# Later issue of the image-tile loads and output stores in the SP queue's step schedule

A Trainium2 kernel in raw Bass, reviewed for correctness before it was run.

## The reference

~~~python
import numpy as np
import jax
import jax.numpy as jnp
def _softmax(x, axis=-1):
    return jax.nn.softmax(x, axis=axis)
def _gelu(x):
    return jax.nn.gelu(x, approximate=True)
def _silu(x):
    return jax.nn.silu(x)
def _sigmoid(x):
    return jax.nn.sigmoid(x)
def _layernorm(x, axis=-1, eps=1e-05):
    m = jnp.mean(x, axis=axis, keepdims=True)
    v = jnp.var(x, axis=axis, keepdims=True)
    return (x - m) / jnp.sqrt(v + eps)
def _scatter_add(tgt, idx, src, axis=0):
    return tgt.at[idx].add(src)
def _segment_sum(src, seg, n):
    return jax.ops.segment_sum(src, seg, n)
kernel_name = 'mk_vit_tower_d1_tok_img768_r4_ec43dc'
def setup_inputs(seed: int=0):
    np.random.seed(seed)
    _w = jnp.asarray
    def _rec_inputs():
        import jax
        import jax.numpy as jnp
        _rk = jax.random.key(seed)
        x = -0.000147625 + 0.999875 * jax.random.normal(jax.random.fold_in(_rk, 1), (128, 12, 224, 224), jnp.float32)
        return x
    x = _rec_inputs()
    def _L0_tok_setup():
        import jax, jax.numpy as jnp
        import numpy as np
        IMG = 224
        PATCH = 16
        EMBED = 192
        C = 12
        B = 64
        key = jax.random.key(seed)
        k1, k2 = jax.random.split(key)
        x = jax.random.normal(k1, (B, C, IMG, IMG), dtype=jnp.float32)
        channel_weights = jax.random.normal(k2, (C, EMBED), dtype=jnp.float32)
        return {'x': x, 'channel_weights': channel_weights}
    _L0_tok_all = _L0_tok_setup()
    _L0_tok_in = {k: v for k, v in _L0_tok_all.items() if k in ('channel_weights',)}
    del _L0_tok_all
    def _L0_attn_setup():
        import jax, jax.numpy as jnp
        import numpy as np
        B, N, C = (64, 80, 192)
        NUM_HEADS = 12
        LENS_Z = 64
        SCALE = (C // NUM_HEADS) ** (-0.5)
        key = jax.random.key(seed)
        k1, k2, k3 = jax.random.split(key, 3)
        x = jax.random.normal(k1, (B, N, C), dtype=jnp.float32)
        proj_w = jax.random.normal(k2, (C, C), dtype=jnp.float32) * 0.02
        proj_b = jax.random.normal(k3, (C,), dtype=jnp.float32) * 0.02
        return {'x': x, 'proj_w': proj_w, 'proj_b': proj_b}
    _L0_attn_all = _L0_attn_setup()
    _L0_attn_in = {k: v for k, v in _L0_attn_all.items() if k in ('proj_w', 'proj_b')}
    del _L0_attn_all
    def _L0_ffn_setup():
        import jax, jax.numpy as jnp
        import numpy as np
        from jax import lax
        DIM = 192
        INTER = 128
        E = 8
        G = 4
        TOPK_G = 2
        TOPK = 2
        ROUTE_SCALE = 1.0
        def _gate(x2, gate_weight, gate_bias):
            T = x2.shape[0]
            scores = jax.nn.sigmoid(x2 @ gate_weight.T)
            s = scores + gate_bias
            sv = s.reshape(T, G, E // G)
            top2, _ = lax.top_k(sv, 2)
            group_scores = top2.sum(-1)
            _, gidx = lax.top_k(group_scores, TOPK_G)
            gmask = jnp.zeros((T, G), bool).at[jnp.arange(T)[:, None], gidx].set(True)
            masked = jnp.where(gmask[:, :, None], sv, -jnp.inf).reshape(T, E)
            _, idx = lax.top_k(masked, TOPK)
            w = jnp.take_along_axis(scores, idx, axis=1)
            w = w / (w.sum(-1, keepdims=True) + 1e-06) * ROUTE_SCALE
            return (w, idx)
        key = jax.random.key(seed)
        ks = jax.random.split(key, 9)
        s = 1.0 / np.sqrt(DIM)
        si = 1.0 / np.sqrt(INTER)
        return {'x': jax.random.normal(ks[0], (4, 1024, DIM), jnp.float32), 'gate_weight': jax.random.uniform(ks[1], (E, DIM), jnp.float32, -s, s), 'gate_bias': jnp.zeros((E,), jnp.float32), 'w1': jax.random.uniform(ks[2], (E, INTER, DIM), jnp.float32, -s, s), 'w2': jax.random.uniform(ks[3], (E, DIM, INTER), jnp.float32, -si, si), 'w3': jax.random.uniform(ks[4], (E, INTER, DIM), jnp.float32, -s, s), 'sw1': jax.random.uniform(ks[5], (INTER, DIM), jnp.float32, -s, s), 'sw2': jax.random.uniform(ks[6], (DIM, INTER), jnp.float32, -si, si), 'sw3': jax.random.uniform(ks[7], (INTER, DIM), jnp.float32, -s, s)}
    _L0_ffn_all = _L0_ffn_setup()
    _L0_ffn_in = {k: v for k, v in _L0_ffn_all.items() if k in ('gate_weight', 'gate_bias', 'w1', 'w2', 'w3', 'sw1', 'sw2', 'sw3')}
    del _L0_ffn_all
    return {'x': x, 'L0_tok_channel_weights': _L0_tok_in['channel_weights'], 'L0_attn_proj_w': _L0_attn_in['proj_w'], 'L0_attn_proj_b': _L0_attn_in['proj_b'], 'L0_ffn_gate_weight': _L0_ffn_in['gate_weight'], 'L0_ffn_gate_bias': _L0_ffn_in['gate_bias'], 'L0_ffn_w1': _L0_ffn_in['w1'], 'L0_ffn_w2': _L0_ffn_in['w2'], 'L0_ffn_w3': _L0_ffn_in['w3'], 'L0_ffn_sw1': _L0_ffn_in['sw1'], 'L0_ffn_sw2': _L0_ffn_in['sw2'], 'L0_ffn_sw3': _L0_ffn_in['sw3']}
def reference(x, L0_tok_channel_weights, L0_attn_proj_w, L0_attn_proj_b, L0_ffn_gate_weight, L0_ffn_gate_bias, L0_ffn_w1, L0_ffn_w2, L0_ffn_w3, L0_ffn_sw1, L0_ffn_sw2, L0_ffn_sw3):
    import jax
    import jax.numpy as jnp
    def _L0_tok_ref(x, channel_weights):
        import jax, jax.numpy as jnp
        import numpy as np
        IMG = 224
        PATCH = 16
        EMBED = 192
        C = 12
        B = 64
        Bb, Cc, H, W = x.shape
        K = PATCH
        n = H // K
        pooled = x.reshape(Bb, Cc, n, K, n, K).sum(axis=(3, 5))
        out = jnp.einsum('bcij,ce->bije', pooled, channel_weights)
        return out.reshape(Bb, n * n, EMBED)
    def _L0_attn_ref(x, proj_w, proj_b):
        import jax, jax.numpy as jnp
        import numpy as np
        B, N, C = (64, 80, 192)
        NUM_HEADS = 12
        LENS_Z = 64
        SCALE = (C // NUM_HEADS) ** (-0.5)
        q = x[:, :LENS_Z]
        k = x[:, LENS_Z:]
        v = k
        attn = jnp.einsum('bqc,bkc->bqk', q, k) * SCALE
        attn = jax.nn.softmax(attn, axis=-1)
        out = jnp.einsum('bqk,bkc->bqc', attn, v)
        out = jnp.transpose(out, (0, 2, 1)).reshape(out.shape[0], -1, C)
        out = out @ proj_w.T + proj_b
        return jnp.concatenate([out, k], axis=1)
    def _L0_ffn_ref(x, gate_weight, gate_bias, w1, w2, w3, sw1, sw2, sw3):
        import jax, jax.numpy as jnp
        import numpy as np
        from jax import lax
        DIM = 192
        INTER = 128
        E = 8
        G = 4
        TOPK_G = 2
        TOPK = 2
        ROUTE_SCALE = 1.0
        def _gate(x2, gate_weight, gate_bias):
            T = x2.shape[0]
            scores = jax.nn.sigmoid(x2 @ gate_weight.T)
            s = scores + gate_bias
            sv = s.reshape(T, G, E // G)
            top2, _ = lax.top_k(sv, 2)
            group_scores = top2.sum(-1)
            _, gidx = lax.top_k(group_scores, TOPK_G)
            gmask = jnp.zeros((T, G), bool).at[jnp.arange(T)[:, None], gidx].set(True)
            masked = jnp.where(gmask[:, :, None], sv, -jnp.inf).reshape(T, E)
            _, idx = lax.top_k(masked, TOPK)
            w = jnp.take_along_axis(scores, idx, axis=1)
            w = w / (w.sum(-1, keepdims=True) + 1e-06) * ROUTE_SCALE
            return (w, idx)
        B, S, D = x.shape
        x2 = x.reshape(-1, D)
        T = x2.shape[0]
        weights, indices = _gate(x2, gate_weight, gate_bias)
        cw = jnp.zeros((T, E), x.dtype).at[jnp.arange(T)[:, None], indices].add(weights)
        h1 = jnp.einsum('td,eid->tei', x2, w1)
        h3 = jnp.einsum('td,eid->tei', x2, w3)
        h = jax.nn.silu(h1) * h3
        y = jnp.einsum('tei,edi,te->td', h, w2, cw)
        z = jax.nn.silu(x2 @ sw1.T) * (x2 @ sw3.T) @ sw2.T
        return (y + z).reshape(B, S, D)
    h = _L0_tok_ref(x, L0_tok_channel_weights)
    h = h + _L0_attn_ref(_layernorm(h, axis=-1), L0_attn_proj_w, L0_attn_proj_b)
    h = h + _L0_ffn_ref(_layernorm(h, axis=-1), L0_ffn_gate_weight, L0_ffn_gate_bias, L0_ffn_w1, L0_ffn_w2, L0_ffn_w3, L0_ffn_sw1, L0_ffn_sw2, L0_ffn_sw3)
    return h
_drawn_inputs = setup_inputs
def setup_inputs(seed=0):
    import zlib
    import numpy as np
    out = dict(_drawn_inputs(seed))
    spreads = {'L0_ffn_gate_bias': (0.0, 0.8)}
    factors = {'L0_attn_proj_w': 8.0,
     'L0_attn_proj_b': 46.313,
     'L0_ffn_gate_weight': 8.0,
     'L0_ffn_w1': 8.0,
     'L0_ffn_w2': 8.0,
     'L0_ffn_w3': 8.0,
     'L0_ffn_sw1': 8.0,
     'L0_ffn_sw2': 8.0,
     'L0_ffn_sw3': 8.0}
    for name, (base, spread) in spreads.items():
        noise = np.random.default_rng([zlib.crc32(name.encode()), seed]).standard_normal(out[name].shape)
        drawn = base * np.exp(spread * noise) if base else spread * noise
        out[name] = jnp.asarray(drawn.astype(out[name].dtype))
    for name, factor in factors.items():
        out[name] = (out[name] * factor).astype(out[name].dtype)
    return out
~~~

## The kernel before

This version passed the check below.

Parts that the change does not touch are left out, as marked.

~~~python
import concourse.bass as bass
from concourse import mybir
from concourse.alu_op_type import AluOpType as ALU
from contextlib import ExitStack
F32 = mybir.dt.float32
BF16 = mybir.dt.bfloat16
F32R = mybir.dt.float32r
ACT = mybir.ActivationFunctionType
AX = mybir.AxisListType
NB, CH, IMG, PATCH = 128, 12, 224, 16
NP = IMG // PATCH
TOK, NQ, D = NP * NP, 64, 192
NK = TOK - NQ
NE, INTER = 8, 128
EX = NE + 1
EPS = 1e-5
GB = 16
NG = NB // GB
CG = 3
HALF = NP // 2
HT = HALF * NP
UNITS = 2 * GB
UC, XC = CH + 2, CH
SPL = 3
ROW = IMG * PATCH
TILES = CG * HALF
SLOTS = 2
CHUNKS = [(True, 0, 512), (True, 512, 512), (False, 0, 512), (False, 2048, 64)]
CHUNKS += [(False, 512 * i, 512) for i in (1, 2, 3)]
TT = [(n + 127) // 128 for _, _, n in CHUNKS]
QCH = 2
EVAC = [sum((t + 1) // 2 for t in TT[QCH:c + 1]) for c in range(len(TT))]
KPAD = 2176
NCH = len(CHUNKS)
STEPS = NCH * EX
GT = 8 + 17
CWCOL = 1024 + GB * NK
SHARE = {"dve": [(0, 5), (5, 9)], "act": [(9, 12), (12, NP)], "pool": None}
SHARE0 = {"dve": [(0, 8)], "act": [(8, 12)], "pool": (12, NP)}
POOL_MAX = 2
ROWS = 3
PLAN = {
    2: [("fin", 0)],
    3: [("tok", 0), ("V", 0)],
    4: [("stats", 0), ("pow", 0)],
    5: [("pow", 1)],
    6: [("stats2", 0), ("pow", 2)],
    7: [("pow", 3), ("PHT", 0), ("VHw", 0), ("Uw", 0)],
    8: [("PHT", 1), ("VHT", 0), ("Uw", 1)],
    9: [("S", 0), ("S", 1), ("Uw", 2)],
    11: [("S", 2), ("VHw", 1)],
    12: [("ET", 0), ("VHT", 1)],
    13: [("ET", 1), ("U", 0)],
    14: [("AH", 0), ("S", 3), ("S", 4)],
    16: [("S", 5), ("U", 1)],
    18: [("U", 2)],
    19: [("ET", 2), ("M", 0)],
    20: [("ET", 3), ("M", 1)],
    21: [("AH", 1), ("U", 3), ("U", 4)],
    22: [("U", 5), ("U", 6)],
    23: [("U", 7), ("M", 2)],
    24: [("M", 3), ("Xw", 0)],
    25: [("H", 0), ("Xw", 1)],
    26: [("H", 1), ("Xw", 2)],
    27: [("H", 2)],
    28: [("H", 3), ("H", 4)],
    29: [("H", 5)],
    30: [("H", 6), ("H", 7)],
    31: [("x2", 0), ("X", 0)],
    32: [("X", 1), ("X", 2)],
    33: [("x2", 1), ("X", 3)],
    34: [("x2", 2), ("X", 4)],
    35: [("X", 5)],
    36: [("XT", 0), ("XT", 1)],
    37: [("x2", 3), ("X", 6)],
    38: [("x2", 4), ("X", 7)],
    39: [("XT", 2)],
    40: [("XT", 3)],
    41: [("GQ", 0)],
    42: [("GQ", 1), ("keyG", 0)],
    43: [("keyG", 1), ("G", 0)],
    57: [("C", 0), ("C", 1)],
    58: [("C", 2), ("C", 6)],
    59: [("C", 3), ("C", 4), ("C", 5)],
}
A_FIRST = 2
GATES = 36
for _s in range(12):
    PLAN[45 + _s] = [("gate", n) for n in range(3 * _s, min(GATES, 3 * _s + 3))] + PLAN.get(45 + _s, [])
ITEMS = [it for s in sorted(PLAN) for it in PLAN[s]]
PE_KINDS = ("tok", "V", "PHT", "VHT", "S", "U", "ET", "AH", "M", "X", "H", "XT", "GQ", "G", "C")
DVE_KINDS = ("tok", "H", "AH", "XT")
ROUNDS = [it for it in ITEMS if it[0] in PE_KINDS]
NR = len(ROUNDS)
R = {it: i for i, it in enumerate(ROUNDS)}
BYDVE = [sum(1 for it in ROUNDS[:i + 1] if it[0] in DVE_KINDS) for i in range(NR)]
BYACT = [i + 1 - BYDVE[i] for i in range(NR)]
S_IMGS = [(0, 3), (3, 3), (6, 2), (8, 3), (11, 3), (14, 2)]
LINKS = 57
CW_RING = 7
CW_AHEAD = 5
CW_USES = NCH * NE
assert CW_USES % CW_RING == 0
LATE = {s: i for i, s in enumerate([4, 6, 8, 10, 12, 13, 16, 19, 22, 25, 29, 36, 38, 41, 46, 49, 52, 55, 58])}
EARLY = {0: 19, 1: 20}
POOL_TILES = TILES + len(LATE)
LATE0 = {s: i for i, s in enumerate([4, 6, 8, 10, 12, 14, 16, 18, 20, 22, 25, 28, 31, 34, 38, 44, 47, 50, 53])}
def items_at(step):
    return PLAN.get(step, [])
def share(g, t):
    return SHARE0 if pool_sums(g, t) else SHARE
def pool_sums(g, t):
    return g.k is None and g.off * TILES + t < POOL_TILES
def tiles_at(g, step, groups_left=2):
    found = []
    if groups_left >= 1 and step in EARLY:
        found.append((g.plus(1), EARLY[step]))
    late = LATE0 if g.off < 0 else LATE
    if groups_left >= 2 and step in late:
        found.append((g.plus(2), late[step]))
    return found
class G:
    def __init__(self, k, off):
        self.k, self.off = k, off
    def plus(self, n):
        return G(self.k, self.off + n)
    @property
    def par(self):
        return self.off % 2
    def num(self):
        return self.off if self.k is None else self.k * 2 + self.off
    def at(self, per_group, n):
        v = self.off * per_group + n
        return v if self.k is None else self.k * (2 * per_group) + v
    def slot(self, t):
        return (self.off * TILES + t) % SLOTS
    def landed(self, t):
        v = 16 * ((self.off * TILES + t) // SLOTS + 1)
        return v if self.k is None else self.k * (16 * 2 * TILES // SLOTS) + v
    def bank(self, r):
        return (self.off * NR + r) % 2
    def stored(self, c):
        def upto(g, c):
            n = 0
            for gg in range(g + 1):
                for cc in range(NCH if gg < g else c + 1):
                    if (gg + cc) % 2 == (g + c) % 2:
                        n += TT[cc]
            return n
        n = upto(self.off, c) * 16
        return n if self.k is None else self.k * (sum(TT) * 16) + n
    def before(self, c):
        return self.stored(c) - 16 * TT[c]
def wait(eng, sem, value):
    if not isinstance(value, int) or value > 0:
        eng.wait_ge(sem, value)
def build(nc, x, cw, proj_w, proj_b, gate_w, gate_b, w1, w2, w3, sw1, sw2, sw3, out):
    ctx = ExitStack()
    with ctx:
        def sb(name, shape, dt=F32):
            return ctx.enter_context(nc.sbuf_tensor(name, shape, dt))
        def sem(name):
            return ctx.enter_context(nc.semaphore(name))
# ... lines 164 to 189 left out
        HR = 3
        ffn = sb("ffn", [128, HR + 2 + CW_RING, 512])
        stage = sb("stage", [128, 2, 4, D])
        Ptok = sb("Ptok", [HT, UNITS, CH])
        V = sb("V", [HT, UNITS, CH + 1])
# ... lines 195 to 197 left out
        SPT = sb("SPT", [HT, UNITS, SPL, SPL, UC], BF16)
        PH = sb("PH", [HT, UNITS, 32])
        PHT = sb("PHT", [128, 2, 4, HT])
        VHT = sb("VHT", [128, 8, NQ])
# ... lines 202 to 210 left out
        silu = [ffn[:, HR + i, :] for i in range(2)]
        cwb = [ffn[:, HR + 2 + i, :] for i in range(CW_RING)]
        cw_rows = nc.dram_tensor("cw_rows", (2, NE, CWCOL), F32).ap()
        VHpad = attw[0:NQ, 0:1024].rearrange("p (b n) -> p b n", b=8)
        E = attw[0:NQ, 1024:1024 + 8 * TOK].rearrange("p (b n) -> p b n", b=8)
        ET = attw[0:HT, 1024 + 8 * TOK:].rearrange("p (u q) -> p u q", u=16)
# ... lines 217 to 227 left out
        WSP = tokT[0:CH, :, :].rearrange("p a b -> p (a b)")[:, 0:SPL * (2 * EX * INTER + NE)].rearrange(
            "p (s n) -> p s n", s=SPL)
        CSP = SPT[0:UC, :, :, :, :].rearrange("p a b c d -> p (a b c d)")[:, 0:SPL * D].rearrange("p (s n) -> p s n", s=SPL)
# ... lines 231 to 242 left out
        bank = [ctx.enter_context(nc.psum_tensor(f"bank{i}", [128, 512], F32)) for i in range(8)]
# ... lines 244 to 251 left out
        cw_out = [sem("cw_out_first"), sem("cw_out_rest")]
        cw_landed = [sem(f"cw_landed{i}") for i in range(CW_RING)]
        l2_step, evac_dve, evac_act = sem("l2_step"), sem("evac_dve"), sem("evac_act")
        out_stored = [sem(f"out_stored{i}") for i in range(2)]
# ... lines 256 to 272 left out
        PREP = [("CWcT", 0), ("CWcT", 1), ("G", 0), ("gate", 0), ("repG", 0), ("gate", 1)]
        PREP += [("W0", i) for i in range(5)] + [("W1", i) for i in range(5)]
        PREP += [("Wc", i) for i in range(5)] + [("w2", i) for i in range(5)] + [("proj", 0), ("proj", 1)]
        WCOLS = 2 * EX * INTER
        def tiles_after(r):
            return [t for t in range(TILES) if min(len(PREP) - 1, 3 + t * 4 // 3) == r]
        P_AT = {it: i for i, it in enumerate(PREP)}
        P_DVE = [kind in ("W0", "W1", "gate") or i % 2 == 0 for i, (kind, _) in enumerate(PREP)]
        P_DVE_N = [sum(P_DVE[:i + 1]) for i in range(len(PREP))]
        P_ACT_N = [i + 1 - P_DVE_N[i] for i in range(len(PREP))]
# ... lines 283 to 311 left out
        def _(sp):
            sp.dma_start(CWn, cw).then_inc(cw_in, 16)
            sp.wait_ge(const_done, 1)
            sp.dma_start(CW14[CH + 1:UC, :], proj_b.rearrange("(a d) -> a d", a=1)).then_inc(pb_in, 16)
            for k, (w, shared) in enumerate(((w1, sw1), (w3, sw3))):
                sp.dma_start(w13_nat[:, k * EX:k * EX + NE, :], w.rearrange("e i d -> i e d")).then_inc(w_in, 16)
                sp.dma_start(w13_nat[:, k * EX + NE, :], shared).then_inc(w_in, 16)
# ... lines 319 to 335 left out
            def load(g, t):
                for s in (dve_summed, act_summed):
                    wait(sp, s, g.at(TILES, t - SLOTS + 1))
                if pool_sums(g, t - SLOTS):
                    wait(sp, pool_read, g.at(TILES, t - SLOTS + 1))
                slot = g.slot(t)
                sp.dma_start(xt[:, slot, :], x_rows(g.num(), t)).then_inc(x_in[slot], 16)
# ... lines 343 to 347 left out
                    sp.wait_ge(evac_dve, g.at(4, 2 * c + 2))
                else:
                    sp.wait_ge(evac_act, g.at(EVAC[-1], EVAC[c]))
                og = out.rearrange("(g b) t d -> g b t d", b=GB)[g.num()]
                for t in range((n + 127) // 128):
                    if query:
                        b0 = (col + 128 * t) // NQ
                        dst = og[b0:b0 + 2, 0:NQ, :]
                    elif n == 512:
                        dst = og[4 * t:4 * t + 4, NQ + col // GB:NQ + col // GB + 32, :]
                    else:
                        dst = og[:, TOK - 4:TOK, :]
                    sp.dma_start(dst, st[0:min(n, 128), t, :]).then_inc(done, 16)
            def load_after(g, t):
                if t + SLOTS < TILES:
                    load(g, t + SLOTS)
                elif g.k is not None or g.off < NG - 1:
                    load(g.plus(1), t + SLOTS - TILES)
            def cw_rows_out(g, step):
                for kind, i in items_at(step):
                    if kind == "C":
                        n = 512 if i < 6 else 64
                        sp.wait_ge(aux_act, g.at(BYACT[-1], BYACT[R[("C", i)]]))
                        sp.dma_start(cw_rows[g.par, :, 512 * i:512 * i + n], cw_stage[i][:, 0:n])\
                          .then_inc(cw_out[1 if i else 0], 16)
            def cw_load(g, step):
                c, e = divmod(step, EX)
                if e == NE:
                    return
                query, col, n = CHUNKS[c]
                use = c * NE + e
                slot = use % CW_RING
                def slot_free(use):
                    back = use - CW_RING
                    wait(sp, h_done, g.at(STEPS, back // NE * EX + back % NE + 1))
                if use == 0:
                    sp.wait_ge(cw_out[0], g.at(16, 16))
                elif use == NE:
                    sp.wait_ge(cw_out[1], g.at(96, 96))
                else:
                    slot_free(use + 1 if use + 1 in (NE, CW_USES) else use)
                at = col if query else 1024 + col
                sp.dma_start(cwb[slot][:, 0:n], cw_rows[g.par, e, at:at + n].partition_broadcast(128))\
                  .then_inc(cw_landed[slot], 16)
            def cw_ahead(g, step, left):
                if left:
                    cw_rows_out(g.plus(1), step)
                if step + CW_AHEAD < STEPS:
                    if g.off >= 0:
                        cw_load(g, step + CW_AHEAD)
                elif left:
                    cw_load(g.plus(1), step + CW_AHEAD - STEPS)
            def ffn_dma(g, left):
                for step in range(STEPS):
                    c, e = divmod(step, EX)
                    for gt_, t in tiles_at(g, step, left):
                        load_after(gt_, t)
                    cw_ahead(g, step, left)
                    if e == 3 and c > 0:
                        store(g, c - 1)
                store(g, NCH - 1)
            for t in range(TILES):
                load_after(G(None, 0), t)
            for step in range(A_FIRST, STEPS):
                for gt_, t in tiles_at(G(None, -1), step):
                    load_after(gt_, t)
                cw_ahead(G(None, -1), step, 1)
            ffn_dma(G(None, 0), 2)
            with sp.Fori(0, 2) as k:
                for off in (1, 2):
                    ffn_dma(G(k, off), 2)
            ffn_dma(G(None, 5), 2)
            ffn_dma(G(None, 6), 1)
            ffn_dma(G(None, 7), 0)
            for s in range(2):
                sp.wait_ge(out_stored[s], sum(TT) * 16 * NG // 2)
        @block.gpsimd
        def _(pool):
            links = [0]
            def link(ins):
                links[0] += 1
                ins.then_inc(pool_link, 1)
                pool.wait_ge(pool_link, links[0])
            nc.gpsimd.memset(CW14[:, :], 1.0).then_inc(const_done, 1)
            link(nc.gpsimd.memset(ident[:, :], 0.0))
            link(nc.gpsimd.affine_select(out=ident[:, :], in_=ident[:, :], compare_op=ALU.not_equal, fill=1.0,
                                         base=0, pattern=[[-1, 128]], channel_multiplier=1))
            nc.gpsimd.tensor_copy(identb[:, :], ident[:, :]).then_inc(const_done, 1)
            nc.gpsimd.memset(mhalf[:, :], -0.5)
            link(nc.gpsimd.memset(rep, 0.0))
            link(nc.gpsimd.affine_select(out=rep.rearrange("p (b c s) -> p b c s", b=GB, c=CH),
                                         in_=rep.rearrange("p (b c s) -> p b c s", b=GB, c=CH),
                                         compare_op=ALU.not_equal, fill=1.0, base=0,
                                         pattern=[[0, GB], [-1, CH], [0, 2]], channel_multiplier=1))
            link(nc.gpsimd.memset(bmask, 0.0))
            for c in range(CH):
                link(nc.gpsimd.affine_select(out=bmask.rearrange("p k (s b) -> p k s b", s=2),
                                             in_=bmask.rearrange("p k (s b) -> p k s b", s=2),
                                             compare_op=ALU.not_equal, fill=1.0, base=-2 * c,
                                             pattern=[[128, CG], [-1, 2], [-2 * CH, GB]], channel_multiplier=1))
            link(nc.gpsimd.memset(rmask, 1.0))
            link(nc.gpsimd.affine_select(out=rmask, in_=rmask, compare_op=ALU.is_ge, fill=0.0, base=0,
                                         pattern=[[-CH, 8]], channel_multiplier=1))
            link(nc.gpsimd.affine_select(out=rmask, in_=rmask, compare_op=ALU.is_ge, fill=0.0, base=CH - 1,
                                         pattern=[[CH, 8]], channel_multiplier=-1))
            for i in range(NE):
                nc.gpsimd.memset(order8[:, i:i + 1], float(NE - i))
            nc.gpsimd.memset(Wx[:, :], 0.0)
            link(nc.gpsimd.memset(keymask[:, :], 1.0))
            link(nc.gpsimd.memset(keymask[0:NQ, 0:GB], 0.0))
            nc.gpsimd.memset(PH[:, :, :], 0.0).then_inc(const_done, 1)
            def pool_tile(g, t, a, b):
                n = (b - a) * PATCH
                src = xt[:, g.slot(t), :].rearrange("p (h w) -> p h w", h=PATCH)[:, :, a * PATCH:b * PATCH]
                kh = kh_sum[:, :, 0:n]
                def add(step, out, in0, in1):
                    nc.gpsimd.tensor_tensor(out=out, in0=in0, in1=in1, op=ALU.add).then_inc(tree_step, 1)
                    pool.wait_ge(tree_step, g.at(2 * TILES, 2 * t + step))
                pool.wait_ge(x_in[g.slot(t)], g.landed(t))
                wait(pool, pool_summed, g.at(TILES, t))
                nc.gpsimd.tensor_tensor(out=kh, in0=src[:, 0:8, :], in1=src[:, 8:16, :],
                                        op=ALU.add).then_inc(pool_read, 1)
                pool.wait_ge(pool_read, g.at(TILES, t + 1))
                add(1, kh[:, 0:4, :], kh[:, 0:4, :], kh[:, 4:8, :])
                add(2, kh[:, 0:2, :], kh[:, 0:2, :], kh[:, 2:4, :])
                wait(pool, rows_used, g.at(TILES, t - ROWS + 1))
                nc.gpsimd.tensor_tensor(out=row_sum[:, t % ROWS, 0:n], in0=kh[:, 0, :], in1=kh[:, 1, :],
                                        op=ALU.add).then_inc(pool_summed, 1)
            def item(g, kind, i):
                if kind == "pow":
# ... lines 478 to 481 left out
                    nc.gpsimd.tensor_tensor(out=stat[:, 3 * a + 1, u], in0=stat[:, 3 * a, u], in1=mhalf[0:HT, u],
                                            op=ALU.pow).then_inc(rstd_ready, 1)
                elif kind == "x2" and i == 0:
                    pool.wait_ge(var_ready, g.at(3, 3))
                    nc.gpsimd.tensor_tensor(out=rq[:, 1, :], in0=rq[:, 0, :], in1=mhalf[:, 0:8],
                                            op=ALU.pow).then_inc(rstd_ready, 1)
            def step_pool(g, step, left):
                for gt_, t in tiles_at(g, step, left):
                    if pool_sums(gt_, t):
                        pool_tile(gt_, t, *share(gt_, t)["pool"])
                if left:
                    for kind, i in items_at(step):
                        item(g.plus(1), kind, i)
            def scale(g, step):
# ... lines 496 to 499 left out
                use = c * NE + e
                slot = use % CW_RING
                pool.wait_ge(cw_landed[slot], g.at(16 * CW_USES // CW_RING, 16 * (use // CW_RING + 1)))
                pool.wait_ge(silu_done, g.at(STEPS, step + 1))
                nc.gpsimd.tensor_tensor(out=cwb[slot][:, 0:n], in0=silu[(g.par + step) % 2][:, 0:n],
                                        in1=cwb[slot][:, 0:n], op=ALU.mult).then_inc(scaled, 1)
            def ffn_pool(g, left):
                for step in range(STEPS):
                    scale(g, step)
                    step_pool(g, step, left)
            for t in range(TILES):
                pool_tile(G(None, 0), t, *share(G(None, 0), t)["pool"])
            pool.wait_ge(ready, 1)
            for step in range(A_FIRST, STEPS):
                step_pool(G(None, -1), step, 2)
            ffn_pool(G(None, 0), 2)
# ... lines 516 to 522 left out
        def _(act):
# ... lines 524 to 534 left out
            def act_tile(g, t, a, b, last_part=True):
# ... lines 536 to 543 left out
                if last_part:
                    last.then_inc(act_summed, 1)
            for r in range(len(PREP)):
                if not P_DVE[r]:
                    prep(r)
# ... lines 549 to 557 left out
            def item(g, kind, i):
                if kind not in PE_KINDS or kind in DVE_KINDS and kind != "XT":
                    return
                r = R[(kind, i)]
# ... lines 562 to 609 left out
            def evacuate(g, c):
                n = CHUNKS[c][2]
                act.wait_ge(l2_step, g.at(STEPS, (c + 1) * EX))
                wait(act, out_stored[(g.par + c) % 2], g.before(c))
                st = stage[:, (g.par + c) % 2, :, :].rearrange("p t d -> p (t d)")
# ... lines 615 to 617 left out
                else:
                    nc.scalar.copy(st[0:n, 0:D], out_ps[0][0:n, 0:D]).then_inc(evac_act, 1)
            def step_act(g, step, left):
                for back in (1, 0):
                    for gt_, t in tiles_at(g, step - back, left):
                        parts = share(gt_, t)["act"]
                        if back < len(parts):
                            act_tile(gt_, t, *parts[back], back == len(parts) - 1)
                if left:
                    for kind, i in items_at(step):
                        item(g.plus(1), kind, i)
            def ffn_act(g, left):
                for step in range(STEPS):
                    c, e = divmod(step, EX)
                    n = CHUNKS[c][2]
                    act.wait_ge(h1_ready, g.at(STEPS, step + 1))
                    wait(act, h_done, g.at(STEPS, step - 1))
                    p = (g.par + step) % 2
                    nc.scalar.activation(silu[p][:, 0:n], h_ps(g, step, 0)[:, 0:n], ACT.Silu).then_inc(silu_done, 1)
                    if e == 1 and c > 2:
                        evacuate(g, c - 1)
                    step_act(g, step, left)
                evacuate(g, NCH - 1)
            act.wait_ge(ready, 1)
            for step in range(A_FIRST, STEPS):
                step_act(G(None, -1), step, 2)
            ffn_act(G(None, 0), 2)
# ... lines 645 to 651 left out
        def _(dve):
# ... lines 653 to 669 left out
            def finish_rows(g, t, lo, hi):
                dve.wait_ge(pool_summed, g.at(TILES, t + 1))
                at = (t % HALF) * NP
                v.tensor_reduce(out=pooled[:, t // HALF, at + lo:at + hi],
                                in_=row_sum[:, t % ROWS, 0:(hi - lo) * PATCH].rearrange("p (j w) -> p j w", w=PATCH),
                                axis=AX.X, op=ALU.add).then_inc(rows_used, 1)
            def dve_sums(g, t, part=0):
                parts = share(g, t)["dve"]
                dve_tile(g, t, *parts[part], part == len(parts) - 1)
                if part == 0 and t > 0 and pool_sums(g, t - 1):
                    finish_rows(g, t - 1, *share(g, t - 1)["pool"])
            plink(v.memset(CWr[8 * CH:128, :, :, :], 0.0))
# ... lines 682 to 729 left out
            def spread_cwc():
# ... lines 731 to 736 left out
                plink(v.memset(SPT[0:NQ, 0:GB, 0, 0, CH + 1:UC], 1.0))
            for r in range(len(PREP)):
                if P_DVE[r]:
                    prep(r)
                for t in tiles_after(r):
                    dve_sums(G(None, 0), t)
                if r == 4:
                    spread_cwc()
            dve.wait_ge(prep_full, len(PREP))
            dve.wait_ge(wx_in, 9 * 16)
            plink(v.memset(VHpad, 0.0))
# ... lines 748 to 767 left out
            def item(g, kind, i):
# ... lines 769 to 772 left out
                if kind == "fin":
                    if pool_sums(g, TILES - 1):
                        finish_rows(g, TILES - 1, *share(g, TILES - 1)["pool"])
                elif kind == "tok":
                    v.tensor_copy(Ptok[:, :, :].rearrange("p (s b) c -> p s b c", s=2),
                                  ps[0:HT, 0:CG * 128].rearrange("p (b c s) -> p s b c", b=GB, c=CH)).then_inc(aux_dve, 1)
                elif kind == "stats":
# ... lines 780 to 783 left out
                    link(g, v.tensor_reduce(out=stat[:, 2, :], in_=val[:, :, 0:CH], axis=AX.X, op=ALU.add))
                    link(g, v.tensor_scalar(stat[:, 2, :], stat[:, 2, :], 1.0 / D, 0.0, ALU.mult, ALU.max))
                    v.tensor_scalar(stat[:, 0, :], stat[:, 2, :], EPS, None, ALU.add).then_inc(var_ready, 1)
                elif kind == "stats2":
# ... lines 788 to 797 left out
                elif kind == "VHw":
# ... lines 799 to 806 left out
                    ins.then_inc(vh_ready, 1)
                elif kind == "Uw" and i == 0:
                    wait(dve, aux_full, g.at(NR, R[("X", 7)] + 1 - NR))
                    link(g, v.tensor_tensor(out=val[:, :, 0:CH], in0=Ptok[:, :, :],
                                            in1=stat[:, 5, :].unsqueeze(2).to_broadcast([HT, UNITS, CH]), op=ALU.mult))
                    link(g, v.tensor_copy(val[:, :, CH:CH + 1], V[:, :, CH:CH + 1]))
                elif kind == "Uw":
                    split3(g, i, val[:, :, :], CH + 1, u_rep)
                elif kind == "Xw" and i == 0:
                    dve.wait_ge(rstd_ready, g.at(5, 4))
                    link(g, v.tensor_tensor(out=stat[:, 7, :], in0=stat[:, 4, :], in1=stat[:, 5, :], op=ALU.mult))
# ... lines 818 to 823 left out
                elif kind == "S_max":
# ... lines 825 to 827 left out
                    v.tensor_reduce(out=sums[:, 0, b0:b0 + nb],
                                    in_=aux[g.bank(r)][0:NQ, 0:nb * NK].rearrange("p (b k) -> p b k", b=nb),
                                    axis=AX.X, op=ALU.max, negate=True).then_inc(max_ready, 1)
                elif kind == "AH":
                    link(g, v.reciprocal(sums[:, 2, 8 * i:8 * i + 8], sums[:, 1, 8 * i:8 * i + 8]))
# ... lines 833 to 836 left out
                elif kind == "H":
                    v.bn_stats(bst[:, i, 0:6], ps[:, 0:D])
                    v.tensor_copy(h2q[:, i, :], ps[:, 0:D]).then_inc(aux_dve, 1)
                elif kind == "x2" and i == 0:
                    dve.wait_ge(aux_dve, g.at(BYDVE[-1], BYDVE[R[("H", 7)]]))
                    dve.sem_inc(dve_passed, 1)
# ... lines 843 to 862 left out
            def gates(g, n):
# ... lines 864 to 885 left out
                elif n == 4:
                    ins = v.tensor_reduce(out=best, in_=ga, axis=AX.X, op=ALU.max)
                elif n == 5:
                    ins = v.tensor_tensor(out=gc, in0=ga, in1=over(best, 4), op=ALU.is_equal)
                elif n == 6:
                    ins = v.tensor_tensor(out=gc, in0=gc, in1=order(4), op=ALU.mult)
                elif n == 7:
                    ins = v.tensor_reduce(out=best, in_=gc, axis=AX.X, op=ALU.max)
                elif n == 8:
                    ins = v.tensor_tensor(out=gb_, in0=gc, in1=over(best, 4), op=ALU.is_equal)
                elif n == 9:
                    ins = v.scalar_tensor_tensor(out=ga, in0=gb_, scalar=-1e30, in1=ga, op0=ALU.mult, op1=ALU.add)
                elif n == 10:
                    ins = v.tensor_reduce(out=best, in_=ga, axis=AX.X, op=ALU.max)
                elif n == 11:
                    ins = v.tensor_tensor(out=ga, in0=ga, in1=over(best, 4), op=ALU.is_equal)
                elif n == 12:
                    ins = v.tensor_tensor(out=ga, in0=ga, in1=order(4), op=ALU.mult)
                elif n == 13:
                    ins = v.tensor_reduce(out=best, in_=ga, axis=AX.X, op=ALU.max)
                elif n == 14:
                    ins = v.tensor_tensor(out=gc, in0=ga, in1=over(best, 4), op=ALU.is_equal)
# ... lines 908 to 915 left out
                elif n == 19:
                    ins = v.tensor_reduce(out=best, in_=b, axis=AX.X, op=ALU.max)
                elif n == 20:
                    ins = v.tensor_tensor(out=c, in0=b, in1=over(best, NE), op=ALU.is_equal)
                elif n == 21:
                    ins = v.tensor_tensor(out=c, in0=c, in1=order(NE), op=ALU.mult)
                elif n == 22:
                    ins = v.tensor_reduce(out=best, in_=c, axis=AX.X, op=ALU.max)
                elif n == 23:
                    ins = v.tensor_tensor(out=d, in0=c, in1=over(best, NE), op=ALU.is_equal)
                elif n == 24:
                    ins = v.scalar_tensor_tensor(out=b, in0=d, scalar=-2e30, in1=b, op0=ALU.mult, op1=ALU.add)
                elif n == 25:
                    ins = v.tensor_reduce(out=best, in_=b, axis=AX.X, op=ALU.max)
                elif n == 26:
                    ins = v.tensor_tensor(out=c, in0=b, in1=over(best, NE), op=ALU.is_equal)
                elif n == 27:
                    ins = v.tensor_tensor(out=c, in0=c, in1=order(NE), op=ALU.mult)
                elif n == 28:
                    ins = v.tensor_reduce(out=best, in_=c, axis=AX.X, op=ALU.max)
                elif n == 29:
                    ins = v.tensor_tensor(out=b, in0=c, in1=over(best, NE), op=ALU.is_equal)
# ... lines 938 to 949 left out
                if n == GATES - 1:
                    ins.then_inc(gates_done, 1)
                    assert links[0] == LINKS, links[0]
                else:
                    links[0] += 1
                    ins.then_inc(dve_link, 1)
            def step_dve(g, step, left):
                if left:
                    for kind, i in items_at(step):
                        item(g.plus(1), "S_max" if kind == "S" else kind, i)
                for back in (1, 0):
                    for gt_, t in tiles_at(g, step - back, left):
                        if back < len(share(gt_, t)["dve"]):
                            dve_sums(gt_, t, back)
            def evacuate(g, c):
                dve.wait_ge(l2_step, g.at(STEPS, (c + 1) * EX))
                wait(dve, out_stored[(g.par + c) % 2], g.before(c))
                for b in range(2):
                    v.tensor_tensor(out=stage[:, (g.par + c) % 2, 2 * b:2 * b + 2, :],
                                    in0=out_ps[b][:, 0:2 * D].rearrange("p (t d) -> p t d", t=2),
                                    in1=h2q[:, 4 * c + 2 * b:4 * c + 2 * b + 2, :], op=ALU.add).then_inc(evac_dve, 1)
            def ffn_dve(g, left):
                for step in range(STEPS):
                    c, e = divmod(step, EX)
                    n = CHUNKS[c][2]
                    if e == 1 and c in (1, 2):
                        evacuate(g, c - 1)
                    p = (g.par + step) % 2
                    if e == NE:
                        dve.wait_ge(silu_done, g.at(STEPS, step + 1))
                    else:
                        dve.wait_ge(scaled, g.at(CW_USES, c * NE + e + 1))
                    dve.wait_ge(h3_ready, g.at(STEPS, step + 1))
                    wait(dve, l2_step, g.at(STEPS, step - HR + 1))
                    v.tensor_tensor(out=h[step % HR][:, 0:n], in0=h_ps(g, step, 1)[:, 0:n],
                                    in1=(silu[p] if e == NE else cwb[(c * NE + e) % CW_RING])[:, 0:n],
                                    op=ALU.mult).then_inc(h_done, 1)
                    step_dve(g, step, left)
            for step in range(A_FIRST, STEPS):
                step_dve(G(None, -1), step, 2)
            ffn_dve(G(None, 0), 2)
# ... lines 991 to 997 left out
        def _(pe):
            mm = nc.tensor.matmul
            pe.wait_ge(const_done, 2)
            for r, (kind, i) in enumerate(PREP):
                ps = aux[r % 2]
                if r >= 2:
# ... lines 1004 to 1058 left out
            pe.wait_ge(ready, 1)
            def products(o, left, right):
                for q in range(len(left)):
                    ins = mm(o, left[q], right[q], start=(q == 0), stop=(q == len(left) - 1))
                return ins
            def item(g, kind, i):
# ... lines 1065 to 1078 left out
                if kind in source:
                    src = R[source[kind]]
                    if kind == "H":
                        src = max(src, R[("U", 7)])
                    if ROUNDS[src][0] in DVE_KINDS:
                        dve_rounds = max(dve_rounds or 0, BYDVE[src])
                    else:
                        act_rounds = max(act_rounds or 0, BYACT[src])
                if act_rounds is not None:
                    wait(pe, aux_act, g.at(BYACT[-1], act_rounds))
                if dve_rounds is not None:
                    wait(pe, aux_dve, g.at(BYDVE[-1], dve_rounds))
                if kind == "tok":
                    for s in (dve_summed, act_summed):
                        pe.wait_ge(s, g.at(TILES, TILES))
                    if pool_sums(g, 0):
                        pe.wait_ge(rows_used, min(POOL_TILES, g.at(TILES, TILES)))
                    for k in range(CG):
                        last = nc.tensor.transpose(ps[0:HT, 128 * k:128 * k + 128], pooled[:, k, :], ident[:, :])
# ... lines 1098 to 1187 left out
            def layer2(g, step):
                c, e = divmod(step, EX)
                query, col, n = CHUNKS[c]
                if e == 0:
# ... lines 1192 to 1195 left out
                    else:
                        pe.wait_ge(evac_act, g.at(EVAC[-1], EVAC[c - 1]))
                pe.wait_ge(h_done, g.at(STEPS, step + 1))
                m = min(n, 128)
                for t in range((n + 127) // 128):
                    o = out_ps[t // 2][0:m, D * (t % 2):D * (t % 2) + D]
                    if e == 0 and not query:
                        mm(o, UTk[g.par][:, col + 128 * t:col + 128 * t + m], CWx[:, :], start=(t % 2 == 0), stop=False,
                           skip_group_check=True)
                    last = mm(o, h[step % HR][:, 128 * t:128 * t + m], W2T[:, e, :],
                              start=(e == 0 and query and t % 2 == 0), stop=(e == NE), skip_group_check=True)
                last.then_inc(l2_step, 1)
            def ffn_pe(g, left):
                for step in range(STEPS):
                    c, e = divmod(step, EX)
                    query, col, n = CHUNKS[c]
                    wait(pe, h_done, g.at(STEPS, step - 1))
                    if step == 0:
                        pe.wait_ge(aux_act, g.at(BYACT[-1], BYACT[-1]))
                    for k, o in ((0, h_ps(g, step, 0)), (1, h_ps(g, step, 1))):
                        if k == 1 and step >= 2:
                            layer2(g, step - 2)
                        w = (k * EX + e) * INTER
# ... lines 1219 to 1224 left out
                        last.then_inc(h1_ready if k == 0 else h3_ready, 1)
                    if left:
                        for kind, i in items_at(step):
                            item(g.plus(1), kind, i)
                layer2(g, STEPS - 2)
                layer2(g, STEPS - 1)
            for kind, i in ITEMS:
                item(G(None, 0), kind, i)
# ... lines 1233 to 1239 left out
INS = ["x", "L0_tok_channel_weights", "L0_attn_proj_w", "L0_attn_proj_b", "L0_ffn_gate_weight", "L0_ffn_gate_bias",
       "L0_ffn_w1", "L0_ffn_w2", "L0_ffn_w3", "L0_ffn_sw1", "L0_ffn_sw2", "L0_ffn_sw3"]
def kernel(**inputs):
# ... lines 1243 to 1247 left out
    for name in INS:
        a = np.ascontiguousarray(inputs[name])
        arrays[f"in_{name}"] = a
        args.append(nc.dram_tensor(f"in_{name}", a.shape, mybir.dt.from_np(a.dtype), kind="ExternalInput").ap())
    out = nc.dram_tensor("out_0", (NB, TOK, D), F32, kind="ExternalOutput").ap()
# ... lines 1253 to 1256 left out
~~~

## The change

The SP queue used to issue the load that refills an image slot at the same step in which the compute engines sum the slot's previous tile, so SP could stand in that wait while combine-weight loads and stores queued behind it. The change runs the load schedule `LOAD_BEHIND = 3` steps behind the compute schedule, by which time the slot should be free and the wait short. Each chunk's output store, except the last chunk's, likewise moves from the fourth to the sixth step of the next chunk, further behind its evacuation. The assertion is extended so that the shifted schedule still fits in a group's 63 steps.

~~~diff
--- before.py
+++ after.py
@@ -96,15 +96,16 @@
 BYDVE = [sum(1 for it in ROUNDS[:i + 1] if it[0] in DVE_KINDS) for i in range(NR)]
 BYACT = [i + 1 - BYDVE[i] for i in range(NR)]
 S_IMGS = [(0, 3), (3, 3), (6, 2), (8, 3), (11, 3), (14, 2)]
 LINKS = 57
+LATE = {s: i for i, s in enumerate([4, 6, 8, 10, 12, 13, 16, 19, 22, 25, 29, 36, 38, 41, 46, 49, 52, 55, 58])}
+EARLY = {0: 19, 1: 20}
+POOL_TILES = TILES + len(LATE)
+LOAD_BEHIND = 3
 CW_RING = 7
 CW_AHEAD = 5
 CW_USES = NCH * NE
-assert CW_USES % CW_RING == 0
-LATE = {s: i for i, s in enumerate([4, 6, 8, 10, 12, 13, 16, 19, 22, 25, 29, 36, 38, 41, 46, 49, 52, 55, 58])}
-EARLY = {0: 19, 1: 20}
-POOL_TILES = TILES + len(LATE)
+assert CW_USES % CW_RING == 0 and max(LATE) + LOAD_BEHIND < STEPS
 LATE0 = {s: i for i, s in enumerate([4, 6, 8, 10, 12, 14, 16, 18, 20, 22, 25, 28, 31, 34, 38, 44, 47, 50, 53])}
 def items_at(step):
     return PLAN.get(step, [])
 def share(g, t):
@@ -399,18 +400,18 @@
                     cw_load(g.plus(1), step + CW_AHEAD - STEPS)
             def ffn_dma(g, left):
                 for step in range(STEPS):
                     c, e = divmod(step, EX)
-                    for gt_, t in tiles_at(g, step, left):
+                    for gt_, t in tiles_at(g, step - LOAD_BEHIND, left):
                         load_after(gt_, t)
                     cw_ahead(g, step, left)
-                    if e == 3 and c > 0:
+                    if e == 5 and c > 0:
                         store(g, c - 1)
                 store(g, NCH - 1)
             for t in range(TILES):
                 load_after(G(None, 0), t)
             for step in range(A_FIRST, STEPS):
-                for gt_, t in tiles_at(G(None, -1), step):
+                for gt_, t in tiles_at(G(None, -1), step - LOAD_BEHIND):
                     load_after(gt_, t)
                 cw_ahead(G(None, -1), step, 1)
             ffn_dma(G(None, 0), 2)
             with sp.Fori(0, 2) as k:
~~~

## The check

The check is the build for the chip, then a run in the instruction-level simulator with its race detector on. The run must end, and the outputs must be finite and agree with the reference within bounds. The ways it can end:

A. it passes
B. a data race: two accesses to the same memory (SBUF, PSUM or DRAM) that nothing orders, a PSUM bank conflict among them
C. a semaphore race: a wait that different increments can meet, or an increment or clear that is not ordered with a wait and can change what the wait sees
D. deadlock or hang: instructions wait on each other for ever, whether the build finds the cycle, the simulator stops, or the run times out
E. NaN or inf turns up in an output or on the way
F. wrong values: finite, but they differ from the reference by more than the check allows
G. a read of memory that was never written or still holds another tile's data, or an access out of bounds
H. the build refuses the kernel: no space, an operand or instruction that the hardware rules do not allow, or a check of the builder such as low-precision accumulation
I. the chip stops the program with an error

## The review, before the run

Constants: `TILES` = 21, `SLOTS` = 2, `STEPS` = 63, `A_FIRST` = 2.

**Steady-state loads.** `load_after(g, t)` refills the slot of tile t with tile t+2. It is now issued at LATE[t]+3, and the new tile is consumed at LATE[t+2]. The smallest gap in `LATE` is 10→13, where load and use share step 13. SP reaches that load after waiting for nothing later than sums finished by step 11 and `h_done` counts near step 10, so no cycle forms. EARLY loads move to steps 3 and 4, for uses at steps 4 and 6. The last load is at 58+3 = 61 < 63, as the assertion requires. Safe.

**Stores.** The store of chunk c-1 waits for `evac_dve` or `evac_act`, which are raised at e == 1 of chunk c. Moving it to e == 5 is harmless. The stage half is next written at e == 1 of chunk c+2, or right after the last step when the final chunk writes it. That write still waits on `out_stored`. Safe.

**Combine-weight ring.** `cw_load` and its waits are unchanged and keep their order. Safe.

**Prologue loads: the least trusted place.** The SP loop is `for step in range(A_FIRST, STEPS): for gt_, t in tiles_at(G(None, -1), step - LOAD_BEHIND)`. It used to ask for steps 2 to 62; now it asks for -1 to 59. Steps 0 and 1 are keys of `EARLY = {0: 19, 1: 20}`. `tiles_at` defaults to `groups_left=2`, so it accepts them. Starting at `A_FIRST` was the only thing that kept EARLY out of the prologue.

- At step 3 the call returns `(G(None, 0), 19)`. `load_after` sees 19+2 = 21, not below `TILES`, and calls `load(G1, 0)`.
- At step 4 it returns `(G(None, 0), 20)` and calls `load(G1, 1)`.

Both loads were already issued by `for t in range(TILES): load_after(G(None, 0), t)`, at t = 19 and 20. DVE, ACT and Pool still start their prologue at step 2 with no shift, so nothing consumes the extra loads.

**What orders the duplicates?** `load(G1, 0)` waits for `dve_summed`, `act_summed` and `pool_read` at 21-1 = 20. `load(G1, 1)` waits for 21. SP passed these waits for the first copies, so the second copies go out at once. Between them SP runs only `cw_ahead` of step 2 and following, which issues nothing there.

SP never waits on `x_in`. Two DMAs therefore write `xt[:, 1, :]`, and two write `xt[:, 0, :]`, with nothing between each pair. The Trainium skill's "DMA: Bandwidth & Descriptors" says that sharing a queue does not order two DMAs' writes; only the completion semaphore does. Identical bytes do not supply an ordering.

**Semaphore counts.** G1 tile 0 is tile 21, in slot 1, and its `landed` value is 16·(21//2+1) = 176. Ten group-0 loads plus the first copy give 176; the duplicate makes 192. The wait for 176 therefore does not cover the duplicate's write, which may overlap the sums' reads.

G1 tile 2 waits for 192, which the duplicate has already supplied, so its sums may read tile 0's data. Slot 0 is one load ahead in the same way. The excess of 16 stays for the whole run, so a wrong result or a semaphore complaint could follow. The unordered pair of writes comes before any consumer's wait.

**Other points.** No shape, dtype, PSUM access or arithmetic changes. Extra increments cannot starve a `wait_ge`, so a hang is unlikely. Both copies read a valid part of x, so nothing is out of bounds. The prologue LATE0 loads end at step 56, inside the loop.

**Repair.** Skip the EARLY entries when the group offset is -1, or start the lookup at step `A_FIRST + LOAD_BEHIND`.

Chances: A 3%, B 63%, C 24%, D 2%, E 1%, F 5%, G 1%, H 1%, I 0%.

Forecast: B

## The result

The version failed with a data race.

~~~text
RaceCondition: Single-core race (core 0)
WRITE(xt) without proper synchronization with prior op WRITE(xt) that updates x_in1 to 176, but this WRITE only waited on x_in1 >= 160. Both are SDMA packets (numbered per (queue, engine) ring, over the whole run, in the order their producers registered them): prior is packets on HWDGE queue of SP (qSPDynamicHW) engines 0,1,2,3,4,5,6,7,8,9,10,11,12,13,14,15 (#52 on engine 0); current is packets on HWDGE queue of SP (qSPDynamicHW) engines 0,1,2,3,4,5,6,7,8,9,10,11,12,13,14,15 (#54 on engine 0): same ring (engine 0), but no packet from #52 up to (not including) #54 carries DMB or WB, and a bit o [cut]
Prior Instruction I-167 :  SP DMACopy wait:S[pool_read]>=20 out=[dt.float32@xt_set+3584:[[7168, 128], [1, 3584]]] in=[dt.float32@in_x_set+9633792:[[25088, 128], [1, 3584]]] queue=qSPDynamicHW mode=Copy oob_is_err=True cce_op=AluOpType.bypass single_packet=False ant_dge_precooked=True  update:S[x_in1]+=16
Current Instruction I-175 :  SP DMACopy wait:S[pool_read]>=20 out=[dt.float32@xt_set+3584:[[7168, 128], [1, 3584]]] in=[dt.float32@in_x_set+9633792:[[25088, 128], [1, 3584]]] queue=qSPDynamicHW mode=Copy oob_is_err=True cce_op=AluOpType.bypass single_packet=False ant_dge_precooked=True  update:S[x_in1]+=16
~~~

## The repair

A later version passed the same check. Against the failing version:

~~~diff
--- before.py
+++ after.py
@@ -404,19 +404,19 @@
                     for gt_, t in tiles_at(g, step - LOAD_BEHIND, left):
                         load_after(gt_, t)
                     cw_ahead(g, step, left)
                     if e == 5 and c > 0:
                         store(g, c - 1)
                 store(g, NCH - 1)
             for t in range(TILES):
                 load_after(G(None, 0), t)
             for step in range(A_FIRST, STEPS):
-                for gt_, t in tiles_at(G(None, -1), step - LOAD_BEHIND):
+                for gt_, t in tiles_at(G(None, -1), step - LOAD_BEHIND) if step - LOAD_BEHIND >= A_FIRST else []:
                     load_after(gt_, t)
                 cw_ahead(G(None, -1), step, 1)
             ffn_dma(G(None, 0), 2)
             with sp.Fori(0, 2) as k:
                 for off in (1, 2):
                     ffn_dma(G(k, off), 2)
             ffn_dma(G(None, 5), 2)
             ffn_dma(G(None, 6), 1)
             ffn_dma(G(None, 7), 0)
~~~

## Why

The cause is the SP prologue line `for gt_, t in tiles_at(G(None, -1), step - LOAD_BEHIND):`, inside `for step in range(A_FIRST, STEPS)`. Before the change the lookup saw steps 2 to 62. With `LOAD_BEHIND = 3` it sees -1 to 59, which takes in 0 and 1, the keys of `EARLY = {0: 19, 1: 20}`. `tiles_at` defaults to `groups_left=2`, so at SP steps 3 and 4 it returns tiles 19 and 20 of group 0.

Those tiles already had their follow-on loads. The preceding loop, `for t in range(TILES): load_after(G(None, 0), t)`, reaches t = 19 and 20, where t + 2 is no longer below 21, and issues `load(g.plus(1), 0)` and `load(g.plus(1), 1)`. SP therefore issues, in order:

1. group 1 tile 0;
2. group 1 tile 1;
3. group 1 tile 0 again;
4. group 1 tile 1 again.

At SP step 2 the shifted lookup finds nothing, and `cw_ahead` issues nothing there.

The tool message matches this arithmetic:

- Both instructions read `in_x_set+9633792`, which is 16·12·224·224: image 16, the start of group 1, tile 0.
- Both write `xt_set+3584`, which is slot 1. Tile 0 of group 1 is tile 21 overall, and 21 % 2 = 1.
- Both carry `S[pool_read]>=20`, from `g.at(TILES, t - SLOTS + 1)` = 21 - 1.

Twenty completed sums prove that tile 19, the previous tenant of slot 1, had landed. Its `landed` value is 16·(19//2 + 1) = 160, the message's `x_in1 >= 160`. The first copy of tile 21 raises the semaphore to 176, and SP waits on nothing that depends on that increment before it issues the second copy. The two writes of slot 1 are unordered. The tool adds that no packet from #52 up to #54 carries a barrier on the shared ring.

The slot 0 pair, group 1 tile 1, repeats the same pattern. The run stopped at the slot 1 report, so slot 0 is counted from the code only.

The repair adds `if step - LOAD_BEHIND >= A_FIRST else []`. The shifted lookup again begins at 2, so the `EARLY` entries stay out of the prologue and each load is issued once. No wanted load is dropped: the smallest key of `LATE0` is 4, reached at SP step 7, and the largest is 53, reached at step 56. This is a cure, not a silencing. The surplus DMAs disappear, and with them the surplus 16 on each `x_in` semaphore.

The other lines of the change remain in the version that passed: the three-step delay in `ffn_dma`, the store moved from `e == 3` to `e == 5`, and the moved constants with the extended assertion. They have nothing to do with the fault.

The evidence does not settle what the failing version would have computed had the run gone on. The surplus counts would also have left later `x_in` waits one load early, but no tool message shows that (not run).

## On a chip

Harm on a chip is possible and depends on timing. The two colliding writes carry the same bytes, but the extra 16 lets later waits pass a load early: group 1 tile 2 waits for `x_in1` at 192, which the duplicate supplies, so its sums can read slot 1 before the new tile lands. This rests on the code's counts and on the Trainium skill's "DMA: Bandwidth & Descriptors", which says that a shared queue does not order writes and that a semaphore shared by two DMAs in flight can pass early; no chip run is shown.

## The review in hindsight

The forecast was right. The deciding step was to list the values of the shifted argument, -1 to 59, and to see that "Starting at `A_FIRST` was the only thing that kept EARLY out of the prologue." It then named the exact duplicate, derived 176 for slot 1, and noted that SP never waits on `x_in`, which is the ordering the tool found missing. The second form of its suggested repair, starting the lookup at step `A_FIRST + LOAD_BEHIND`, is in effect the repair that passed.

One detail was loose. It said that between the copies "SP runs only `cw_ahead` of step 2 and following". Between the two copies of group 1 tile 0, SP also issues the first copy of tile 1, with its waits for 21. The conclusion stands, because 21 finished sums prove that tile 20 was read and say nothing about whether the new load of slot 1 has landed.

## What to carry to other kernels

When a lookup by loop index is shifted, list the values it now takes at both ends of every loop that calls it, and check each against every table behind the lookup. A start bound may have been keeping some entries out, as `A_FIRST` did here; the added assertion guarded only the upper end. Count how often each load is issued across a prologue and the loop after it: a duplicate DMA issued without a wait on the first one's completion is an unordered write even with identical bytes, and it leaves its completion semaphore ahead of the running count that later waits expect.
